# A change to a kernel

A Trainium2 kernel in raw Bass. Each change is traced through the code before it is run; then its result is given, and at the end why.

## The reference

~~~python
import numpy as np
import jax
import jax.numpy as jnp
def _softmax(x, axis=-1):
    return jax.nn.softmax(x, axis=axis)
def _gelu(x):
    return jax.nn.gelu(x, approximate=True)
def _silu(x):
    return jax.nn.silu(x)
def _sigmoid(x):
    return jax.nn.sigmoid(x)
def _layernorm(x, axis=-1, eps=1e-05):
    m = jnp.mean(x, axis=axis, keepdims=True)
    v = jnp.var(x, axis=axis, keepdims=True)
    return (x - m) / jnp.sqrt(v + eps)
def _scatter_add(tgt, idx, src, axis=0):
    return tgt.at[idx].add(src)
def _segment_sum(src, seg, n):
    return jax.ops.segment_sum(src, seg, n)
kernel_name = 'mk_adj_resnorm_d1_adj_r2_d9d0b1'
def setup_inputs(seed: int=0):
    np.random.seed(seed)
    _w = jnp.asarray
    def _rec_inputs():
        import jax
        import jax.numpy as jnp
        _gk = jax.random.key(seed)
        x = -0.0005207 + 1.001 * jax.random.normal(jax.random.fold_in(_gk, 1), (8192, 128), jnp.float32)
        _a = jax.random.bernoulli(jax.random.fold_in(_gk, 2), 0.000488281, (8192, 8192))
        _a = jnp.logical_or(_a, jnp.swapaxes(_a, -1, -2))
        _a = jnp.logical_or(_a, jnp.eye(8192, dtype=bool))
        _af = _a.astype(jnp.float32)
        adj = _af
        return (x, adj)
    x, adj = _rec_inputs()
    def _L0_gnn_setup():
        import jax, jax.numpy as jnp
        import numpy as np
        NEG_INF = -9000000000000000.0
        NEG_SLOPE = 0.2
        key = jax.random.key(seed)
        k1, k2, k3, k4 = jax.random.split(key, 4)
        N, d_in, d_out = (4096, 128, 128)
        x = jax.random.normal(k1, (N, d_in), dtype=jnp.float32)
        adj = jax.random.randint(k2, (N, N), 0, 2).astype(jnp.float32)
        W = jax.random.normal(k3, (d_in, d_out), dtype=jnp.float32) * (1.0 / np.sqrt(d_in))
        a = jax.random.normal(k4, (2 * d_out,), dtype=jnp.float32) * (1.0 / np.sqrt(2 * d_out))
        return {'x': x, 'adj': adj, 'W': W, 'a': a}
    _L0_gnn_all = _L0_gnn_setup()
    _L0_gnn_in = {k: v for k, v in _L0_gnn_all.items() if k in ('W', 'a')}
    del _L0_gnn_all
    return {'x': x, 'adj': adj, 'L0_gnn_W': _L0_gnn_in['W'], 'L0_gnn_a': _L0_gnn_in['a']}
def reference(x, adj, L0_gnn_W, L0_gnn_a):
    import jax
    import jax.numpy as jnp
    def _L0_gnn_ref(x, adj, W, a):
        import jax, jax.numpy as jnp
        import numpy as np
        NEG_INF = -9000000000000000.0
        NEG_SLOPE = 0.2
        d_out = W.shape[1]
        Wh = x @ W
        e_src = Wh @ a[:d_out]
        e_dst = Wh @ a[d_out:]
        e = jax.nn.leaky_relu(e_src[:, None] + e_dst[None, :], NEG_SLOPE)
        N = Wh.shape[0]
        mask = (adj > 0) | jnp.eye(N, dtype=bool)
        e = jnp.where(mask, e, NEG_INF)
        alpha = jax.nn.softmax(e, axis=1)
        h = alpha @ Wh
        return h
    x = _layernorm(x + _L0_gnn_ref(x, adj, L0_gnn_W, L0_gnn_a), axis=-1)
    return x
_drawn_inputs = setup_inputs
def setup_inputs(seed=0):
    import zlib
    import numpy as np
    out = dict(_drawn_inputs(seed))
    spreads = {}
    factors = {}
    for name, (base, spread) in spreads.items():
        noise = np.random.default_rng([zlib.crc32(name.encode()), seed]).standard_normal(out[name].shape)
        drawn = base * np.exp(spread * noise) if base else spread * noise
        out[name] = jnp.asarray(drawn.astype(out[name].dtype))
    for name, factor in factors.items():
        out[name] = (out[name] * factor).astype(out[name].dtype)
    return out
~~~

## The kernel

This version passes the check below. Parts that the changes do not touch are left out, as marked.

~~~python
import concourse.bass as bass
from concourse import mybir
from contextlib import ExitStack
def gat_resnorm_kernel(nc: bass.Bass, x_dram: bass.AP, adj_dram: bass.AP, w_dram: bass.AP, a_dram: bass.AP,
# ... lines 5 to 10 stand in the diff
    AX = mybir.AxisListType
    P = 128
    N, D = x_dram.shape
    SLOPE = 0.2
# ... lines 15 to 55 stand in the diff
        x_sb = sb("x_sb", [P, NG, G, D], fp32)
        xt = sb("xt", [P, XT, GR], fp32)
        w_ext = sb("w_ext", [P, D + 2], fp32)
        wt = sb("wt", [P, D], fp32)
        a_sb = sb("a_sb", [P, 2], fp32)
        ident = sb("ident", [P, P], fp32)
        st = sb("st", [P, 2, RT], fp32)
        tmax_p = sb("tmax_p", [P, 1], fp32)
        tneg_p = sb("tneg_p", [P, 1], fp32)
        tneg = sb("tneg", [P, 1], fp32)
        wide = sb("wide", [P, 1], i32)
        above = sb("above", [P, RT], fp32)
        den = sb("den", [P, G], fp32)
        tmax = sb("tmax", [P, 1], fp32)
        shift8 = sb("shift8", [P, 1], fp32)
        shift2 = sb("shift2", [P, 1], fp32)
        q = sb("q", [P, RT], fp32)
# ... lines 73 to 79 stand in the diff
        rden = sb("rden", [P, G], fp32)
        y = sb("y", [P, G, D], fp32)
        stats = sb("stats", [P, G, 6], fp32)
        mv = sb("mv", [P, G, 2], fp32)
        eps_sb = sb("eps_sb", [P, 1], fp32)
# ... lines 85 to 92 stand in the diff
        w_max = sb("w_max", [P, 3], fp32)
        w_exp = sb("w_exp", [P, 1], fp32)
        w_add = sb("w_add", [P, 1], fp32)
        w_den = sb("w_den", [P, 3], fp32)
        w_px = sb("w_px", [P, D], fp32)
        w_pxt = sb("w_pxt", [P, D], fp32)
        w_y = sb("w_y", [P, D], fp32)
        w_o = sb("w_o", [P, D], fp32)
        w_mean = sb("w_mean", [P, 2], fp32)
        w_sq = sb("w_sq", [P, D], fp32)
        w_var = sb("w_var", [P, 1], fp32)
        w_std = sb("w_std", [P, 2], fp32)
        tr = [ctx.enter_context(nc.psum_tensor(f"tr{k}", [P, 512], fp32)) for k in range(TR)]
# ... lines 106 to 114 stand in the diff
        diag_in = sem("diag_in")
        adj_in = [sem(f"adj_in{k}") for k in range(AR)]
        zeroed = sem("zeroed")
        ident_ready = sem("ident_ready")
        consts_ready = sem("consts_ready")
        wt_psum = sem("wt_psum")
        wt_ready = sem("wt_ready")
        wa_psum = sem("wa_psum")
        wext_ready = sem("wext_ready")
        xt_psum = sem("xt_psum")
        xt_ready = sem("xt_ready")
        wh_psum = sem("wh_psum")
        st_ready = sem("st_ready")
        tmaxp_ready = sem("tmaxp_ready")
        tmax_ready = sem("tmax_ready")
        shift_ready = sem("shift_ready")
        v_ready = sem("v_ready")
        q_ready = sem("q_ready")
        above_ready = sem("above_ready")
        rhocol_ready = sem("rhocol_ready")
        tneg_step = sem("tneg_step")
        tnegp_ready = sem("tnegp_ready")
        tneg_ready = sem("tneg_ready")
        wide_ready = sem("wide_ready")
        self_step = sem("self_step")
        ones_ready = sem("ones_ready")
        whv_ready = sem("whv_ready")
        rho_psum = sem("rho_psum")
        rho_ready = sem("rho_ready")
        rho_t_psum = sem("rho_t_psum")
        rho_rows_ready = sem("rho_rows_ready")
# ... lines 146 to 152 stand in the diff
        acc_taken = sem("acc_taken")
        den_ready = sem("den_ready")
        rden_ready = sem("rden_ready")
        y_ready = sem("y_ready")
        stats_ready = sem("stats_ready")
        var_ready = sem("var_ready")
        std_ready = sem("std_ready")
        rstd_ready = sem("rstd_ready")
        o_ready = sem("o_ready")
        o_out = sem("o_out")
        w_tnext_ready = sem("w_tnext_ready")
# ... lines 164 to 169 stand in the diff
        w_nums = sem("w_nums")
        w_tr = sem("w_tr")
        w_copied = sem("w_copied")
        w_mult = sem("w_mult")
        w_px_ready = sem("w_px_ready")
        w_pxt_psum = sem("w_pxt_psum")
        w_pxt_ready = sem("w_pxt_ready")
        w_h = sem("w_h")
        w_var_ready = sem("w_var_ready")
        w_std_ready = sem("w_std_ready")
        w_o_ready = sem("w_o_ready")
        w_out = sem("w_out")
# ... lines 182 to 225 stand in the diff
            pool.wait_ge(zeroed, 1)
# ... lines 227 to 236 stand in the diff
            pool.wait_ge(acc_taken, FIRST)
            pool.wait_ge(ones_ready, 1)
            pool.wait_ge(v_ready, 1)
            for k in range(0, RT, VC):
                piece = whv[:, k:k + VC, 0:DE]
                nc.gpsimd.tensor_tensor(piece, piece, v[:, k:k + VC].unsqueeze(2).broadcast_to([P, VC, DE]),
                                        ALU.mult).then_inc(whv_ready, 1)
            pool.wait_ge(tnegp_ready, 1)
            nc.gpsimd.partition_all_reduce(tneg[:, :], tneg_p[:, :], P,
                                           bass.bass_isa.ReduceOp.max).then_inc(tneg_ready, 1)
        @block.scalar
        def _(act):
            act.dma_start(w_ext[:, 0:D], w_dram).then_inc(w_in, 16)
            with nc.allow_non_contiguous_dma(reason="a_src and a_dst as columns"):
                act.dma_start(a_sb[:, :], a_dram.rearrange("(k p) -> p k", p=P)).then_inc(a_in, 16)
            def copy_xt(g):
                act.wait_ge(xt_psum, g + 1)
                if g >= XT:
                    act.wait_ge(wh_psum, (g - XT + 1) * (G // WB))
# ... lines 256 to 272 stand in the diff
            act.wait_ge(shift_ready, 1)
            act.wait_ge(st_ready, 1)
            act.wait_ge(above_ready, 1)
            nc.scalar.activation(rho_col[:, 0:RT], above[:, :], ACT.Exp, scale=-(1.0 - SLOPE)).then_inc(rhocol_ready, 1)
            nc.scalar.activation(v[:, :], st[:, 1, :], ACT.Exp, bias=shift2[:, :], scale=SLOPE).then_inc(v_ready, 1)
            nc.scalar.activation(q[:, :], st[:, 1, :], ACT.Exp, bias=shift8[:, :],
# ... lines 279 to 288 stand in the diff
            act.wait_ge(wide_ready, 1)
            is_wide = act.value_load(wide[0:1, 0:1], min_val=0, max_val=1)
            with act.If(is_wide > 0):
                with act.Fori(0, RT) as r:
                    act.wait_ge(w_scores, r + 1)
                    nc.scalar.activation(e_row, e_row, ACT.Exp, bias=w_max[:, 2:3], accum_out=w_den[:, 0:1])
                    nc.scalar.activation(w_exp[:, :], w_self[:, 1:2], ACT.Exp, bias=w_max[:, 2:3]).then_inc(w_nums, 1)
                    for k in range(RT):
                        act.wait_ge(w_tr, r * RT + (k + 1))
                        if k >= PR:
                            act.wait_ge(w_mult, r * RT + (k - PR + 1))
                        nc.scalar.copy(pt[:, k % PR, 0:P], tr[k % TR][:, 0:P]).then_inc(w_copied, 1)
                    act.wait_ge(w_pxt_psum, r + 1)
                    nc.scalar.copy(w_pxt[:, :], tr[0][:, 0:P]).then_inc(w_pxt_ready, 1)
                    act.wait_ge(w_var_ready, r + 1)
                    nc.scalar.activation(w_std[:, 0:1], w_var[:, :], ACT.Sqrt, scale=1.0 / D,
                                         bias=eps_sb[:, :]).then_inc(w_std_ready, 1)
        @block.vector
        def _(dve):
            nc.vector.memset(rho_col[:, RT:P], 0.0)
            nc.vector.memset(eps_sb[:, :], EPS).then_inc(consts_ready, 1)
            dve.wait_ge(wt_psum, 1)
            nc.vector.tensor_copy(wt[:, :], rho_ps[:, 0:D]).then_inc(wt_ready, 1)
            dve.wait_ge(w_in, 16)
            dve.wait_ge(wa_psum, 1)
            nc.vector.tensor_copy(w_ext[:, D:D + 2], acc[0][:, 0:2]).then_inc(wext_ready, 1)
            with dve.Fori(0, FIRST // G) as b:
                for k in range(G):
                    dve.wait_ge(wh_psum, b * G + (k + 1))
                    nc.vector.tensor_copy(whv[:, bass.ds(b * (G * WB) + k * WB, WB), :],
                                          acc_wh[k]).then_inc(acc_taken, 1)
            dve.wait_ge(acc_taken, FIRST)
            nc.vector.reduce_max(tmax_p[:, :], whv[:, :, D + 1], AX.X).then_inc(tmaxp_ready, 1)
            nc.vector.tensor_copy(st[:, :, :], whv[:, :, D:D + 2].rearrange("p t k -> p k t")).then_inc(st_ready, 1)
            dve.wait_ge(st_ready, 1)
            nc.vector.memset(whv[:, :, D:D + 1], 1.0).then_inc(ones_ready, 1)
            dve.wait_ge(tmax_ready, 1)
            nc.vector.tensor_scalar(shift8[:, :], tmax[:, :], -(1.0 - SLOPE), None, ALU.mult)
            nc.vector.tensor_scalar(shift2[:, :], tmax[:, :], -SLOPE, None, ALU.mult).then_inc(shift_ready, 1)
            nc.vector.tensor_scalar(above[:, :], st[:, 0, :], tmax[:, :], 0.0, ALU.add, ALU.max).then_inc(above_ready, 1)
# ... lines 329 to 347 stand in the diff
                    dve.wait_ge(acc_ready, g * G)
                elif not first:
# ... lines 350 to 356 stand in the diff
                    nc.vector.scalar_tensor_tensor(
                        out=num[:, a, :], in0=whv[:, bass.ds(g * G + a, 1), 0:DE].rearrange("p t d -> p (t d)"),
                        scalar=self_num[:, bass.ds(g * G + a, 1)], in1=acc[a][:, 0:DE],
                        op0=ALU.mult, op1=ALU.add).then_inc(acc_taken, 1)
            def invert_denominators(g):
                dve.wait_ge(acc_taken, g * G + (FIRST + G))
                nc.vector.tensor_scalar(den[:, :], num[:, :, D], TINY, None, ALU.max).then_inc(den_ready, 1)
                dve.wait_ge(den_ready, g + 1)
                nc.vector.reciprocal(rden[:, :], den[:, :]).then_inc(rden_ready, 1)
            def add_residual(g):
                dve.wait_ge(rden_ready, g + 1)
                for a in range(G):
                    nc.vector.scalar_tensor_tensor(out=y[:, a, :], in0=num[:, a, 0:D], scalar=rden[:, a:a + 1],
                                                   in1=x_sb[:, bass.ds(g, 1), a, :].rearrange("p g d -> p (g d)"),
                                                   op0=ALU.mult, op1=ALU.add).then_inc(y_ready, 1)
            def row_stats(g):
                for a in range(G):
                    dve.wait_ge(y_ready, g * G + (a + 1))
                    last = nc.vector.bn_stats(stats[:, a, :], y[:, a, :])
                last.then_inc(stats_ready, 1)
            def row_variances():
                for a in range(G):
                    last = nc.vector.bn_aggr(mv[:, a, :], stats[:, a, :])
                last.then_inc(var_ready, 1)
            def invert_std(g):
                dve.wait_ge(std_ready, g + 1)
                nc.vector.reciprocal(rstd[:, :], std[:, :]).then_inc(rstd_ready, 1)
            def normalise(g):
# ... lines 385 to 398 stand in the diff
            pair(0, 0, True)
            dve.wait_ge(rho_t_psum, 1)
            nc.vector.tensor_copy(rho_rows[:, :], rho_t_ps[0:RT, 0:P]).then_inc(rho_rows_ready, 1)
            self_loops()
            span_of_t()
            with dve.Fori(1, NP) as p:
                pair(0, p, False)
# ... lines 406 to 413 stand in the diff
                    numerators(g, 0, k, False)
                    if k == 1:
                        take_sums(g - 1)
                    elif k == 3:
                        invert_denominators(g - 1)
                    elif k == 4:
                        add_residual(g - 1)
                    elif k == 6:
                        row_stats(g - 1)
                    elif k == 8:
                        row_variances()
                    elif k == PAIR - 2:
# ... lines 426 to 433 stand in the diff
            row_stats(NG - 1)
            dve.wait_ge(stats_ready, NG)
            row_variances()
            invert_std(NG - 1)
            normalise(NG - 1)
            def wide_tile(r):
                own = [0]
                def tied(instruction, least):
# ... lines 442 to 451 stand in the diff
                tied(nc.vector.tensor_tensor(w_t[:, 1:2], w_t[:, 0:1], t_i, ALU.max), base)
                tied(nc.vector.tensor_tensor(w_max[:, 0:1], w_t[:, 1:2], s_i, ALU.add), base)
                tied(nc.vector.scalar_tensor_tensor(out=w_max[:, 1:2], in0=w_max[:, 0:1], scalar=SLOPE,
                                                    in1=w_max[:, 0:1], op0=ALU.mult, op1=ALU.max), base)
                tied(nc.vector.tensor_scalar(w_max[:, 2:3], w_max[:, 1:2], -1.0, None, ALU.mult), base)
                tied(nc.vector.tensor_tensor(w_self[:, 0:1], s_i, t_i, ALU.add), base)
                tied(nc.vector.scalar_tensor_tensor(out=w_self[:, 1:2], in0=w_self[:, 0:1], scalar=SLOPE,
                                                    in1=w_self[:, 0:1], op0=ALU.mult, op1=ALU.max), base)
                tied(nc.vector.tensor_scalar(e_row, e_row, s_i, None, ALU.add), base)
                nc.vector.scalar_tensor_tensor(out=e_row, in0=e_row, scalar=SLOPE, in1=e_row,
                                               op0=ALU.mult, op1=ALU.max).then_inc(w_scores, 1)
                dve.wait_ge(w_nums, r + 1)
                tied(nc.vector.scalar_tensor_tensor(out=w_add[:, :], in0=adj_ii, scalar=0.0, in1=w_exp[:, :],
                                                    op0=ALU.is_le, op1=ALU.mult), base)
                tied(nc.vector.tensor_tensor(w_den[:, 1:2], w_den[:, 0:1], w_add[:, :], ALU.add), base)
                tied(nc.vector.reciprocal(w_den[:, 2:3], w_den[:, 1:2]), base)
                dve.wait_ge(w_mult, r * RT + RT)
                nc.vector.scalar_tensor_tensor(out=w_px[:, :], in0=x_i, scalar=w_add[:, :], in1=acc[0][:, 0:D],
                                               op0=ALU.mult, op1=ALU.add).then_inc(w_px_ready, 1)
                dve.wait_ge(w_h, r + 1)
                tied(nc.vector.scalar_tensor_tensor(out=w_y[:, :], in0=acc[1][:, 0:D], scalar=w_den[:, 2:3], in1=x_i,
                                                    op0=ALU.mult, op1=ALU.add), base)
                tied(nc.vector.reduce_sum(w_mean[:, 0:1], w_y[:, :], AX.X), base)
                tied(nc.vector.tensor_scalar(w_mean[:, 1:2], w_mean[:, 0:1], 1.0 / D, None, ALU.mult), base)
                tied(nc.vector.tensor_scalar(w_y[:, :], w_y[:, :], w_mean[:, 1:2], None, ALU.subtract), base)
                tied(nc.vector.tensor_tensor(w_sq[:, :], w_y[:, :], w_y[:, :], ALU.mult), base)
                nc.vector.reduce_sum(w_var[:, :], w_sq[:, :], AX.X).then_inc(w_var_ready, 1)
# ... lines 479 to 499 stand in the diff
        @block.tensor
        def _(pe):
            pe.wait_ge(ident_ready, 1)
            pe.wait_ge(w_in, 16)
# ... lines 504 to 510 stand in the diff
                    last = nc.tensor.transpose(tr[g % TR][:, a * P:(a + 1) * P], x_sb[:, g, a, :], ident[:, :])
                last.then_inc(xt_psum, 1)
            def project_x(g):
                pe.wait_ge(xt_ready, g + 1)
                for a in range(G):
                    k = (g * G + a) // WB
                    if k >= G and a % WB == 0:
                        pe.wait_ge(acc_taken, k - G + 1)
                    last = nc.tensor.matmul(acc_wh[k % G][:, a % WB, :], xt[:, g % XT, a * P:(a + 1) * P],
                                            w_ext[:, :], start=True, stop=True)
                    if a % WB == WB - 1:
                        last.then_inc(wh_psum, 1)
            transpose_x(0)
            pe.wait_ge(wt_ready, 1)
            pe.wait_ge(a_in, 16)
            nc.tensor.matmul(acc[0][:, 0:2], wt[:, :], a_sb[:, :], start=True, stop=True).then_inc(wa_psum, 1)
            pe.wait_ge(wext_ready, 1)
            for g in range(NG):
# ... lines 529 to 550 stand in the diff
                            pe.wait_ge(acc_taken, (g - 1) * G + (FIRST + a + 1))
                        mm = nc.tensor.matmul(
                            acc[a][:, 0:DE], pt[:, k % PR, a * P:(a + 1) * P],
                            whv[:, bass.ds(p * PAIR + k, 1), 0:DE].rearrange("p t d -> p (t d)"),
                            start=first and k == 0, stop=last and k == PAIR - 1)
                        if last and k == PAIR - 1:
# ... lines 557 to 565 stand in the diff
                                           rho_col[:, a:a + 1].broadcast_to([P, P]), ident[:, :])
# ... lines 567 to 581 stand in the diff
                with pe.Fori(0, NG) as c:
                    pe.wait_ge(w_tnext_ready, c + 1)
                    for a in range(G):
# ... lines 585 to 603 stand in the diff
                    pe.wait_ge(w_pxt_ready, r + 1)
                    nc.tensor.matmul(acc[1][:, 0:D], w_pxt[:, :], w_ext[:, 0:D], start=True, stop=True).then_inc(w_h, 1)
_INS = ["x", "adj", "L0_gnn_W", "L0_gnn_a"]
_OUTS = [((8192, 128), "float32")]
def kernel(**inputs):
    import numpy as _np
    import concourse.bacc as _bacc
    from concourse import mybir as _mybir
    from concourse.bass_utils import run_bass_kernel_spmd as _run
    nc = _bacc.Bacc("TRN2", target_bir_lowering=False, num_devices=1)
    arrays, args = {}, []
    for name in _INS:
        a = _np.ascontiguousarray(inputs[name])
        arrays[f"in_{name}_dram"] = a
        args.append(nc.dram_tensor(f"in_{name}_dram", a.shape, _mybir.dt.from_np(a.dtype), kind="ExternalInput").ap())
    for i, (shape, dtype) in enumerate(_OUTS):
        dt = _mybir.dt.from_np(_np.dtype(dtype))
        args.append(nc.dram_tensor(f"out_{i}_dram", shape, dt, kind="ExternalOutput").ap())
# ... lines 622 to 624 left out
~~~

## The check

Each version is built for the chip and then run in the instruction-level simulator with its race detector on. The run must end, and the outputs must be finite and agree with the reference within bounds. A version can fail by a data race, a semaphore race, a deadlock, NaN or inf, wrong values, a read of memory that it has not written, or a refusal by the build. The simulator fills memory that was never written with NaN and refuses most reads of bytes that still belong to an earlier tile.

## Change 1, to the kernel above

~~~diff
--- before.py
+++ after.py
@@ -5,6 +5,7 @@
                        out_dram: bass.AP):
     fp32 = mybir.dt.float32
     i32 = mybir.dt.int32
+    u32 = mybir.dt.uint32
     u8 = mybir.dt.uint8
     ALU = mybir.AluOpType
     ACT = mybir.ActivationFunctionType
@@ -15,41 +16,50 @@
     EPS = 1e-5
     RT = N // P
     G = 4
+    Q = 4
+    S = P // Q
     GR = G * P
     NG = RT // G
-    CH = 1024
+    H = 2
+    CH = Q * G * H * S
+    CQ = CH // Q
     CT = CH // P
     NC = N // CH
     PAIR = 2 * CT
     NP = NC // 2
     AR = 4
-    MR = 2
-    PK = 4
+    WORDS = GR
+    WG = NC * H
+    MR = 4
+    MT = 2
     TR = 2
     PR = 4
-    LEAD = TR - 1
-    BC = CT // PK
     XT = 4
     WB = 2
     FIRST = RT // WB
     X_PIECES = [0, 1, 2, 4, 8, NG]
     DE = D + 1
-    VC = 8
+    VC = 4
     RANGE = 40.0
     TINY = 1e-30
     LOW = -1e30
     MASK_SCALE = 2.0 ** -23
-    x_tiles = x_dram.rearrange("(g p a) d -> p g a d", p=P, a=G)
-    out_tiles = out_dram.rearrange("(g p a) d -> p g a d", p=P, a=G)
-    adj_tiles = adj_dram.rearrange("(g p a) j -> p g a j", p=P, a=G)
+    nodes = dict(b=Q, a=G, h=H, r=S)
+    x_rows = x_dram.rearrange("(n b a h r) d -> r n b h a d", **nodes)
+    out_rows = out_dram.rearrange("(n b a h r) d -> r n b h a d", **nodes)
+    adj_rows = adj_dram.rearrange("(n b a h r) j -> r n h (b a) j", **nodes)
+    adj_tile_rows = adj_dram.rearrange("(n b a h r) j -> r n b h a j", **nodes)
+    def quadrant(b):
+        return slice(b * S, (b + 1) * S)
     ctx = ExitStack()
     with ctx:
         def sb(name, shape, dt):
             return ctx.enter_context(nc.sbuf_tensor(name, shape, dt))
         def sem(name):
             return ctx.enter_context(nc.semaphore(name))
-        adj_sb = sb("adj_sb", [P, AR, G, CH], fp32)
-        mask_sb = sb("mask_sb", [P, MR, G, CH], u8)
+        adj_sb = sb("adj_sb", [P, AR, Q * G, CQ], fp32)
+        mask_sb = sb("mask_sb", [P, MR, WORDS * G], u8)
+        mask_t = sb("mask_t", [P, MT, WORDS], u32)
         rho = sb("rho", [P, N], fp32)
         whv = sb("whv", [P, RT, D + 2], fp32)
         pt = sb("pt", [P, PR, GR], fp32)
@@ -73,7 +83,7 @@
         v = sb("v", [P, RT], fp32)
         rho_col = sb("rho_col", [P, P], fp32)
         rho_rows = sb("rho_rows", [RT, P], fp32)
-        diag = sb("diag", [P, NG, G, 1], fp32)
+        diag = sb("diag", [P, RT], fp32)
         top = sb("top", [P, RT], fp32)
         self_num = sb("self_num", [P, RT], fp32)
         num = sb("num", [P, G, DE], fp32)
@@ -85,8 +95,9 @@
         std = sb("std", [P, G], fp32)
         rstd = sb("rstd", [P, G], fp32)
         o_sb = sb("o_sb", [P, G, D], fp32)
-        e_row = adj_sb[:, 0:2, :, :].rearrange("p s g c -> p (s g c)")
-        t_row = adj_sb[:, 2:4, :, :].rearrange("p s g c -> p (s g c)")
+        e_row = adj_sb[:, 0:2, :, :].rearrange("p s m c -> p (s m c)")
+        t_row = adj_sb[:, 2:4, :, :].rearrange("p s m c -> p (s m c)")
+        w_x = rho.rearrange("p (k d) -> p k d", d=D)
         t_next = sb("t_next", [P, G], fp32)
         w_t = sb("w_t", [P, 2], fp32)
         w_self = sb("w_self", [P, 2], fp32)
@@ -106,9 +117,9 @@
         acc = [ctx.enter_context(nc.psum_tensor(f"acc{a}", [P, 512], fp32)) for a in range(G)]
         rho_ps = ctx.enter_context(nc.psum_tensor("rho_ps", [P, 512], fp32))
         rho_t_ps = ctx.enter_context(nc.psum_tensor("rho_t_ps", [P, 512], fp32))
-        rho_dram = nc.dram_tensor("rho_rows_dram", (RT, P), fp32, kind="Internal").ap()
+        rho_dram = nc.dram_tensor("rho_dram", (RT, P), fp32, kind="Internal").ap()
         acc_wh = [t[:, :].rearrange("p (w c) -> p w c", w=WB)[:, :, 0:D + 2] for t in acc]
-        tr_mask = [[t[:, :].bitcast(u8).rearrange("p (i h) -> p i h", h=PK)[:, :, h] for h in range(PK)] for t in tr]
+        mask_bytes = [mask_t[:, k, :].bitcast(u8).rearrange("p (i a) -> p i a", a=G) for k in range(MT)]
         x_in = [sem(f"x_in{k}") for k in range(len(X_PIECES) - 1)]
         w_in = sem("w_in")
         a_in = sem("a_in")
@@ -146,7 +157,7 @@
         rho_out = sem("rho_out")
         rho_in = sem("rho_in")
         mask_ready = sem("mask_ready")
-        tr_ready = sem("tr_ready")
+        mask_t_ready = sem("mask_t_ready")
         pt_ready = sem("pt_ready")
         pt_used = sem("pt_used")
         acc_ready = sem("acc_ready")
@@ -164,6 +175,7 @@
         w_spread = sem("w_spread")
         w_trow_ready = sem("w_trow_ready")
         w_free = sem("w_free")
+        w_x_in = sem("w_x_in")
         w_in_adj = sem("w_in_adj")
         w_own = sem("w_own")
         w_scores = sem("w_scores")
@@ -182,44 +194,64 @@
         block = ctx.enter_context(nc.Block())
         @block.sync
         def _(sp):
-            def load_adj(g, c):
-                sp.dma_start(adj_sb[:, c % AR, :, :],
-                             adj_tiles[:, bass.ds(g, 1), :, c * CH:(c + 1) * CH]).then_inc(adj_in[c % AR], 16)
-            def store(g):
-                sp.wait_ge(o_ready, g + 1)
-                sp.dma_start(out_tiles[:, bass.ds(g, 1), :, :], o_sb[:, :, :]).then_inc(o_out, 16)
+            def load_adj(n, h, c):
+                for b in range(Q):
+                    sp.dma_start(adj_sb[quadrant(b), c % AR, :, :],
+                                 adj_rows[:, bass.ds(n, 1), h, :, c * CH + b * CQ:c * CH + (b + 1) * CQ]
+                                 ).then_inc(adj_in[c % AR], 16)
+            def spread_rho(n, h):
+                sp.dma_start(rho[:, bass.ds((n * H + h) * GR, GR)],
+                             rho_dram[bass.ds((n * H + h) * G, G), :].rearrange("a i -> (a i)").unsqueeze(0)
+                             .broadcast_to([P, GR])).then_inc(rho_in, 16)
+            def store(n, h):
+                sp.wait_ge(o_ready, n * H + (h + 1))
+                for b in range(Q):
+                    sp.dma_start(out_rows[:, bass.ds(n, 1), b, h, :, :], o_sb[quadrant(b), :, :]).then_inc(o_out, 16)
+            def group(n, h):
+                spread_rho(n, h)
+                for c in range(NC):
+                    sp.wait_ge(mask_ready, n * (H * WG) + (h * WG + (c - AR + 1) * H))
+                    load_adj(n, h, c)
             for k in range(len(X_PIECES) - 1):
-                r = slice(X_PIECES[k], X_PIECES[k + 1])
-                sp.dma_start(x_sb[:, r, :, :], x_tiles[:, r, :, :]).then_inc(x_in[k], 16)
+                for g in range(X_PIECES[k], X_PIECES[k + 1]):
+                    for b in range(Q):
+                        sp.dma_start(x_sb[quadrant(b), g, :, :], x_rows[:, g // H, b, g % H, :, :]).then_inc(x_in[k], 16)
             for c in range(NC):
                 if c == AR:
                     sp.wait_ge(rho_rows_ready, 1)
                     sp.dma_start(rho_dram, rho_rows[:, :]).then_inc(rho_out, 16)
-                if c == AR + 1:
-                    sp.wait_ge(rho_out, 16)
-                    sp.dma_start(rho[:, GR:N],
-                                 rho_dram[G:RT, :].rearrange("t p -> (t p)").unsqueeze(0).broadcast_to([P, N - GR])
-                                 ).then_inc(rho_in, 16)
                 if c >= AR:
-                    sp.wait_ge(mask_ready, (c - AR + 1) * G)
-                load_adj(0, c)
-            with sp.Fori(1, NG) as g:
-                for c in range(NC):
-                    sp.wait_ge(mask_ready, g * (NC * G) + (c - AR + 1) * G)
-                    load_adj(g, c)
-                store(g - 1)
-            store(NG - 1)
-            sp.wait_ge(o_out, 16 * NG)
+                    sp.wait_ge(mask_ready, (c - AR + 1) * H)
+                load_adj(0, 0, c)
+            sp.wait_ge(rho_out, 16)
+            for h in range(1, H):
+                group(0, h)
+                store(0, h - 1)
+            with sp.Fori(1, NG // H) as n:
+                for h in range(H):
+                    group(n, h)
+                    if h == 0:
+                        store(n - 1, H - 1)
+                    else:
+                        store(n, h - 1)
+            store(NG // H - 1, H - 1)
+            sp.wait_ge(o_out, 16 * Q * NG)
             sp.wait_ge(wide_ready, 1)
             is_wide = sp.value_load(wide[0:1, 0:1], min_val=0, max_val=1)
             with sp.If(is_wide > 0):
-                with sp.Fori(0, NG) as g:
-                    for a in range(G):
-                        sp.wait_ge(w_free, g * G + (a + 1))
-                        sp.dma_start(e_row, adj_tiles[:, bass.ds(g, 1), a, :]).then_inc(w_in_adj, 16)
-                        sp.wait_ge(w_o_ready, g * G + (a + 1))
-                        sp.dma_start(out_tiles[:, bass.ds(g, 1), a, :], w_o[:, :]).then_inc(w_out, 16)
-                sp.wait_ge(w_out, 16 * RT)
+                sp.dma_start(w_x, x_dram.rearrange("(k p) d -> p k d", p=P)).then_inc(w_x_in, 16)
+                with sp.Fori(0, NG // H) as n:
+                    for k in range(H * G):
+                        h, a = k // G, k % G
+                        sp.wait_ge(w_free, n * (H * G) + (k + 1))
+                        for b in range(Q):
+                            sp.dma_start(e_row[quadrant(b), :],
+                                         adj_tile_rows[:, bass.ds(n, 1), b, h, a, :]).then_inc(w_in_adj, 16)
+                        sp.wait_ge(w_o_ready, n * (H * G) + (k + 1))
+                        for b in range(Q):
+                            sp.dma_start(out_rows[:, bass.ds(n, 1), b, h, a, :],
+                                         w_o[quadrant(b), :]).then_inc(w_out, 16)
+                sp.wait_ge(w_out, 16 * Q * RT)
         @block.gpsimd
         def _(pool):
             nc.gpsimd.memset(ident[:, :], 0.0).then_inc(zeroed, 1)
@@ -227,10 +259,11 @@
             nc.gpsimd.affine_select(out=ident[:, :], in_=ident[:, :], compare_op=ALU.not_equal, fill=1.0, base=0,
                                     pattern=[[-1, P]], channel_multiplier=1).then_inc(ident_ready, 1)
             with nc.allow_non_contiguous_dma(reason="the diagonal of adj"):
-                for a in range(G):
-                    pool.dma_start(diag[:, :, a, :],
-                                   bass.AP(tensor=adj_dram.tensor, offset=a * (N + 1),
-                                           ap=[[G * (N + 1), P], [GR * (N + 1), NG], [1, 1]])).then_inc(diag_in, 16)
+                for k in range(Q * H * G):
+                    b, h, a = k // (H * G), k // G % H, k % G
+                    pool.dma_start(diag[quadrant(b), h * G + a:RT:H * G],
+                                   bass.AP(tensor=adj_dram.tensor, offset=(((b * G + a) * H + h) * S) * (N + 1),
+                                           ap=[[N + 1, S], [CH * (N + 1), NG // H], [1, 1]])).then_inc(diag_in, 16)
             pool.wait_ge(tmaxp_ready, 1)
             nc.gpsimd.partition_all_reduce(tmax[:, :], tmax_p[:, :], P,
                                            bass.bass_isa.ReduceOp.max).then_inc(tmax_ready, 1)
@@ -256,17 +289,24 @@
                 nc.scalar.copy(xt[:, g % XT, :], tr[g % TR][:, :]).then_inc(xt_ready, 1)
             for g in range(NG - G):
                 copy_xt(g)
-            act.wait_ge(adj_in[0], 16)
-            for a in range(G):
-                copy_xt(NG - G + a)
-                nc.scalar.activation(mask_sb[:, 0, a, :], adj_sb[:, 0, a, :].bitcast(i32), ACT.Relu,
-                                     scale=MASK_SCALE).then_inc(mask_ready, 1)
-            def mask(g, c, first):
-                act.wait_ge(adj_in[c % AR], g * (16 * NC // AR) + 16 * (c // AR + 1))
-                if not (first and c < MR):
-                    act.wait_ge(tr_ready, g * (NC * BC) + (c - MR + 1) * BC)
-                nc.scalar.activation(mask_sb[:, c % MR, :, :], adj_sb[:, c % AR, :, :].bitcast(i32),
-                                     ACT.Relu, scale=MASK_SCALE).then_inc(mask_ready, G)
+            act.wait_ge(adj_in[0], 16 * Q)
+            def mask(slot, w, rows=slice(0, Q * G)):
+                return nc.scalar.activation(
+                    mask_sb[:, (slot * H + w) % MR, :].rearrange("p (m r a) -> p m r a", r=S, a=G)[:, rows, :, :],
+                    adj_sb[:, slot, :, :].bitcast(i32).rearrange("p m (a h r) -> p h m r a", a=G, h=H)[:, w, rows, :, :],
+                    ACT.Relu, scale=MASK_SCALE)
+            for k in range(G):
+                copy_xt(NG - G + k)
+                half = Q * G // 2
+                last = mask(0, k // 2, slice(k % 2 * half, k % 2 * half + half))
+                if k % 2 == 1:
+                    last.then_inc(mask_ready, 1)
+            def mask_chunk(g, c, first):
+                act.wait_ge(adj_in[c % AR], g * (16 * Q * NC // AR) + 16 * Q * (c // AR + 1))
+                for w in range(H):
+                    if not (first and c * H + w < MR):
+                        act.wait_ge(mask_t_ready, g * WG + (c * H + w - MR + 1))
+                    mask(c % AR, w).then_inc(mask_ready, 1)
             def std_of(g):
                 act.wait_ge(var_ready, g + 1)
                 nc.scalar.activation(std[:, :], mv[:, :, 1], ACT.Sqrt, bias=eps_sb[:, :]).then_inc(std_ready, 1)
@@ -279,10 +319,10 @@
                                  scale=1.0 - SLOPE).then_inc(q_ready, 1)
             act.wait_ge(consts_ready, 1)
             for c in range(1, NC):
-                mask(0, c, True)
+                mask_chunk(0, c, True)
             with act.Fori(1, NG) as g:
                 for c in range(NC):
-                    mask(g, c, False)
+                    mask_chunk(g, c, False)
                     if c == 2:
                         std_of(g - 1)
             std_of(NG - 1)
@@ -329,19 +369,28 @@
             dve.wait_ge(q_ready, 1)
             def self_loops():
                 dve.wait_ge(rhocol_ready, 1)
+                dve.wait_ge(diag_in, 16 * Q * H * G)
                 nc.vector.tensor_tensor(top[:, :], rho_col[:, 0:RT], q[:, :], ALU.max).then_inc(self_step, 1)
                 dve.wait_ge(self_step, 1)
-                dve.wait_ge(diag_in, 16 * G)
-                nc.vector.scalar_tensor_tensor(out=self_num[:, :], in0=diag.rearrange("p g a o -> p (g a o)"),
+                nc.vector.scalar_tensor_tensor(out=self_num[:, :], in0=diag[:, :],
                                                scalar=0.0, in1=top[:, :],
                                                op0=ALU.is_le, op1=ALU.mult).then_inc(self_step, 1)
             def span_of_t():
                 nc.vector.tensor_reduce(tneg_p[:, :], st[:, 1, :], AX.X, ALU.min).then_inc(tneg_step, 1)
                 dve.wait_ge(tneg_step, 1)
                 nc.vector.tensor_scalar(tneg_p[:, :], tneg_p[:, :], -1.0, None, ALU.mult).then_inc(tnegp_ready, 1)
-            def numerators(g, p, k, first):
-                if k % PK == 0:
-                    dve.wait_ge(tr_ready, g * (NC * BC) + p * (2 * BC) + (k // PK + 1))
+            def transpose_mask(g, p, w, first):
+                dve.wait_ge(mask_ready, g * WG + p * (2 * H) + (w + 1))
+                if not (first and w < MT):
+                    dve.wait_ge(pt_ready, g * RT + p * PAIR + (w - MT + 1) * G)
+                nc.vector.transpose(mask_t[:, w % MT, :].rearrange("p (a b i) -> p b a i", a=G, b=Q),
+                                    mask_sb[:, w % MR, :].bitcast(u32).rearrange("p (b a r) -> p b a r", a=G, b=Q)
+                                    ).then_inc(mask_t_ready, 1)
+            def numerators(g, p, k, first, final=False):
+                if k % G == 0:
+                    dve.wait_ge(mask_t_ready, g * WG + p * (2 * H) + (k // G + 1))
+                if k % G == 1 and not (final and k + G > PAIR):
+                    transpose_mask(g, p, k // G + 1, first)
                 if not isinstance(p, int) or k >= PR:
                     dve.wait_ge(pt_used, g * (RT - 1) + p * PAIR + (k - PR + 1))
                 elif k == PR - 1 and not first:
@@ -350,7 +399,7 @@
                     dve.wait_ge(pt_used, (g - 1) * (RT - 1) + (RT + k - PR + 1))
                 nc.vector.scalar_tensor_tensor(
                     out=pt[:, k % PR, :], in0=rho[:, bass.ds(g * GR, GR)], scalar=q[:, bass.ds(p * PAIR + k, 1)],
-                    in1=tr_mask[k // PK % TR][k % PK], op0=ALU.max, op1=ALU.min).then_inc(pt_ready, 1)
+                    in1=mask_bytes[k // G % MT][:, :, k % G], op0=ALU.max, op1=ALU.min).then_inc(pt_ready, 1)
             def take_sums(g):
                 for a in range(G):
                     dve.wait_ge(acc_ready, g * G + (a + 1))
@@ -385,14 +434,15 @@
                 dve.wait_ge(rstd_ready, g + 1)
                 dve.wait_ge(var_ready, g + 1)
                 if not isinstance(g, int) or g > 0:
-                    dve.wait_ge(o_out, g * 16)
+                    dve.wait_ge(o_out, g * (16 * Q))
                 for a in range(G):
                     last = nc.vector.tensor_scalar(o_sb[:, a, :], y[:, a, :], mv[:, a, 0:1], rstd[:, a:a + 1],
                                                    ALU.subtract, ALU.mult)
                 last.then_inc(o_ready, 1)
-            def pair(g, p, first):
+            def pair(g, p, first, final=False):
                 for k in range(PAIR):
-                    numerators(g, p, k, first)
+                    numerators(g, p, k, first, final)
+            transpose_mask(0, 0, 0, True)
             dve.wait_ge(rho_psum, 1)
             nc.vector.tensor_copy(rho[:, 0:GR], rho_ps[:, :]).then_inc(rho_ready, 1)
             dve.wait_ge(rho_ready, 1)
@@ -406,8 +456,8 @@
             dve.wait_ge(tneg_ready, 1)
             nc.vector.tensor_scalar(wide[:, :], tneg[:, :], tmax[:, :], RANGE, ALU.add, ALU.is_ge).then_inc(wide_ready, 1)
             dve.wait_ge(self_step, 2)
-            dve.wait_ge(rho_in, 16)
-            with dve.Fori(1, NG) as g:
+            def first_pair(g):
+                dve.wait_ge(rho_in, g * 16)
                 for k in range(PAIR):
                     if k == 8:
                         dve.wait_ge(stats_ready, g)
@@ -426,8 +476,14 @@
                         invert_std(g - 1)
                     elif k == PAIR - 1:
                         normalise(g - 1)
+            with dve.Fori(1, NG - 1) as g:
+                first_pair(g)
                 with dve.Fori(1, NP) as p:
                     pair(g, p, False)
+            first_pair(NG - 1)
+            with dve.Fori(1, NP - 1) as p:
+                pair(NG - 1, p, False)
+            pair(NG - 1, NP - 1, False, True)
             take_sums(NG - 1)
             invert_denominators(NG - 1)
             add_residual(NG - 1)
@@ -442,10 +498,10 @@
                     own[0] += 1
                     instruction.then_inc(w_own, 1)
                     dve.wait_ge(w_own, least + own[0])
-                s_i, t_i, adj_ii = st[:, 0, bass.ds(r, 1)], st[:, 1, bass.ds(r, 1)], diag_flat[:, bass.ds(r, 1)]
+                s_i, t_i, adj_ii = st[:, 0, bass.ds(r, 1)], st[:, 1, bass.ds(r, 1)], diag[:, bass.ds(r, 1)]
                 x_i = x_sb.rearrange("p g a d -> p (g a) d")[:, bass.ds(r, 1), :].rearrange("p t d -> p (t d)")
                 base = r * W_OWN
-                dve.wait_ge(w_in_adj, r * 16 + 16)
+                dve.wait_ge(w_in_adj, r * (16 * Q) + 16 * Q)
                 tied(nc.vector.tensor_scalar(e_row, e_row, 0.0, LOW, ALU.is_le, ALU.mult), base)
                 tied(nc.vector.tensor_tensor(e_row, e_row, t_row, ALU.add), base)
                 tied(nc.vector.reduce_max(w_t[:, 0:1], e_row, AX.X), base)
@@ -479,21 +535,23 @@
                 dve.wait_ge(w_std_ready, r + 1)
                 tied(nc.vector.reciprocal(w_std[:, 1:2], w_std[:, 0:1]), base)
                 nc.vector.tensor_scalar(w_o[:, :], w_y[:, :], w_std[:, 1:2], None, ALU.mult).then_inc(w_o_ready, 1)
-                dve.wait_ge(w_out, r * 16 + 16)
+                dve.wait_ge(w_out, r * (16 * Q) + 16 * Q)
                 dve.sem_inc(w_free, 1)
                 return own[0]
             W_OWN = 19
-            diag_flat = diag.rearrange("p g a o -> p (g a o)")
-            t_row_tiles = t_row.rearrange("p (c w a) -> p c a w", w=P, a=G)
+            t_row_tiles = t_row.rearrange("p (n b a h r) -> p n h a b r", **nodes)
             is_wide = dve.value_load(wide[0:1, 0:1], min_val=0, max_val=1)
             with dve.If(is_wide > 0):
-                dve.wait_ge(o_out, 16 * NG)
-                with dve.Fori(0, NG) as c:
-                    nc.vector.tensor_copy(t_next[:, :], st[:, 1, bass.ds(c * G, G)]).then_inc(w_tnext_ready, 1)
-                    dve.wait_ge(w_spread, c + 1)
-                    nc.vector.tensor_copy(t_row_tiles[:, bass.ds(c, 1), :, :].rearrange("p c a w -> p (c a) w"),
-                                          rho_ps[:, :].rearrange("p (a w) -> p a w", a=G)).then_inc(w_trow_ready, 1)
-                    dve.wait_ge(w_trow_ready, c + 1)
+                dve.wait_ge(o_out, 16 * Q * NG)
+                with dve.Fori(0, NG // H) as n:
+                    for h in range(H):
+                        nc.vector.tensor_copy(t_next[:, :], st[:, 1, bass.ds(n * (H * G) + h * G, G)]
+                                              ).then_inc(w_tnext_ready, 1)
+                        dve.wait_ge(w_spread, n * H + (h + 1))
+                        nc.vector.tensor_copy(t_row_tiles[:, bass.ds(n, 1), h, :, :, :].rearrange("p n a b r -> p (n a) b r"),
+                                              rho_ps.rearrange("p (a b r) -> p a b r", a=G, b=Q)
+                                              ).then_inc(w_trow_ready, 1)
+                        dve.wait_ge(w_trow_ready, n * H + (h + 1))
                 dve.sem_inc(w_free, 1)
                 with dve.Fori(0, RT) as r:
                     assert wide_tile(r) == W_OWN
@@ -504,7 +562,8 @@
             nc.tensor.transpose(rho_ps[:, 0:D], w_ext[:, 0:D], ident[:, :]).then_inc(wt_psum, 1)
             def transpose_x(g):
                 if g in X_PIECES:
-                    pe.wait_ge(x_in[X_PIECES.index(g)], 16)
+                    k = X_PIECES.index(g)
+                    pe.wait_ge(x_in[k], 16 * Q * (X_PIECES[k + 1] - g))
                 if g >= TR:
                     pe.wait_ge(xt_ready, g - TR + 1)
                 for a in range(G):
@@ -529,22 +588,11 @@
                 if g + 1 < NG:
                     transpose_x(g + 1)
                 project_x(g)
-            def transpose_mask(g, p, m):
-                if m % BC == 0:
-                    pe.wait_ge(mask_ready, g * (NC * G) + p * (2 * G) + (m // BC + 1) * G)
-                words = mask_sb[:, m // BC % MR, :, :].bitcast(fp32).rearrange(
-                    "p a (c w r) -> p a c r w", w=P, r=G // PK)[:, :, m % BC // (G // PK), m % (G // PK), :]
-                for a in range(G):
-                    last = nc.tensor.transpose(tr[m % TR][:, a * P:(a + 1) * P], words[:, a, :], ident[:, :])
-                last.then_inc(tr_ready, 1)
-            def pair(g, p, first, last, final, scaled=False):
+            def pair(g, p, first, last, scaled=False):
                 for k in range(PAIR):
                     if scaled and k % VC == 0:
                         pe.wait_ge(whv_ready, p * (PAIR // VC) + (k // VC + 1))
                     n = g * RT + p * PAIR + k
-                    m = k // PK + LEAD
-                    if k % PK == 0 and (m < 2 * BC or not final):
-                        transpose_mask(g, p, m)
                     pe.wait_ge(pt_ready, n + 1)
                     for a in range(G):
                         if first and k == 0:
@@ -557,9 +605,6 @@
                             mm.then_inc(acc_ready, 1)
                         elif a == G - 1:
                             mm.then_inc(pt_used, 1)
-            pe.wait_ge(xt_ready, NG)
-            for m in range(LEAD):
-                transpose_mask(0, 0, m)
             pe.wait_ge(rhocol_ready, 1)
             for a in range(G):
                 last = nc.tensor.transpose(rho_ps[:, a * P:(a + 1) * P],
@@ -567,15 +612,14 @@
             last.then_inc(rho_psum, 1)
             pe.wait_ge(consts_ready, 1)
             nc.tensor.transpose(rho_t_ps[:, 0:P], rho_col[:, :], ident[:, :]).then_inc(rho_t_psum, 1)
-            def group(g, scaled=False, final=False):
-                pair(g, 0, True, False, False, scaled)
+            def group(g, scaled=False):
+                pair(g, 0, True, False, scaled)
                 with pe.Fori(1, NP - 1) as p:
-                    pair(g, p, False, False, False, scaled)
-                pair(g, NP - 1, False, True, final, scaled)
+                    pair(g, p, False, False, scaled)
+                pair(g, NP - 1, False, True, scaled)
             group(0, scaled=True)
-            with pe.Fori(1, NG - 1) as g:
+            with pe.Fori(1, NG) as g:
                 group(g)
-            group(NG - 1, final=True)
             pe.wait_ge(wide_ready, 1)
             is_wide = pe.value_load(wide[0:1, 0:1], min_val=0, max_val=1)
             with pe.If(is_wide > 0):
@@ -585,19 +629,19 @@
                         last = nc.tensor.transpose(rho_ps[:, a * P:(a + 1) * P],
                                                    t_next[:, a:a + 1].broadcast_to([P, P]), ident[:, :])
                     last.then_inc(w_spread, 1)
-                e_tiles = e_row.rearrange("p (c w a) -> p c a w", w=P, a=G)
+                pe.wait_ge(w_x_in, 16)
                 with pe.Fori(0, RT) as r:
                     pe.wait_ge(w_nums, r + 1)
                     for k in range(RT + 1):
                         if k < RT:
                             if k >= TR:
                                 pe.wait_ge(w_copied, r * RT + (k - TR + 1))
-                            nc.tensor.transpose(tr[k % TR][:, 0:P], e_tiles[:, k // G, k % G, :],
+                            nc.tensor.transpose(tr[k % TR][:, 0:P], e_row[:, k * P:(k + 1) * P],
                                                 ident[:, :]).then_inc(w_tr, 1)
                         if k > 0:
                             pe.wait_ge(w_copied, r * RT + k)
                             nc.tensor.matmul(acc[0][:, 0:D], pt[:, (k - 1) % PR, 0:P],
-                                             x_sb[:, (k - 1) // G, (k - 1) % G, :],
+                                             w_x[:, k - 1, :],
                                              start=k == 1, stop=k == RT).then_inc(w_mult, 1)
                     pe.wait_ge(w_px_ready, r + 1)
                     nc.tensor.transpose(tr[0][:, 0:P], w_px[:, :], ident[:, :]).then_inc(w_pxt_psum, 1)
~~~

### Trace

1. The diff, in order.
- Constants: Q=4, S=32, H=2, CH=1024, CQ=256, CT=8, NC=8, PAIR=16, NP=4, WORDS=512, WG=16, MR=4, MT=2, VC=4, with RT=64 and NG=16. Node views are permuted. `mask_t` is new; `adj_sb`, `mask_sb` and `diag` are reshaped.
- `mask_bytes` replaces `tr_mask`; `mask_t_ready` replaces `tr_ready`; `w_x_in` is new.
- SP: four quadrant DMAs per transfer, and rho spread per group. Pool: 32 diagonal DMAs.
- ACT: mask per word block `w`.
- DVE: `transpose_mask`, `numerators`, `first_pair`, and a peeled last pair of the last group.
- PE: mask transposes are removed. The wide branch changes layout.

2. Do the permutations agree? Partition (b',r') of `adj_sb` holds row n·1024+b·256+a·64+h·32+r' at m=(b,a), and columns c·1024+b'·256+a'·64+w·32+r. ACT puts byte a' into word m·32+r. The 32x32 transpose puts that word on partition (b',r) at position a·128+b·32+r'. This is the target order of `x_rows`. Byte a' of word block (c,w) is source tile (2c+w)·4+a', which is k=4·word+byte. The orders agree. The Trainium skill's VectorE page says DVE transposes 32x32 blocks, which is all this layout needs.

3. Adjacency loads. Each slot receives 4·16=64 per chunk, and ACT waits `g*128 + 64*(c//AR+1)`. A slot is loaded again only after `mask_ready`. At g=1, c=0 the wait is 16-6=10, the two words of each of chunks 0 to 4, so slot 0 is free. The first chunk is masked in halves, and `mask_ready` rises on the second half of each word. ACT is a strict FIFO by the ScalarE/TensorE queue notes, and SP needs 2, which covers all halves. All four DMAs of a load must land for the full 64, so partial increments cannot satisfy the wait.

4. Rho spread. Could spread g+1 fill the count waited on for g? `store(g-1)` waits `o_ready >= g`, which follows DVE's `rho_in >= g*16` in `first_pair(g)`, and spread g+1 is issued after that store. Only one is in flight. The DRAM write is covered by `rho_out`. `o_out` similarly uses 64 per group and `normalise` waits for all g·64.

5. Mask buffers. `mask_sb` slot (2c+w)%4 is rewritten after `mask_t_ready >= g*16+2c+w-3`. For w index 4 that is 1, the transpose of word 0. `mask_t` slot w%2 waits `pt_ready >= g*64+p*16+(w-1)*4`; at k=13, w=4 this is 12, and numerators 8..11 used that slot. DVE has by then issued 13 numerators, so the wait can be met. At g=15, p=3, k=13, `k+G > PAIR` skips the transpose of a word that does not exist. Total transposes are 256, equal to the masks.

6. Deadlock at the start? SP holds chunk 4 until `rho_rows_ready`, which follows pair(0,0). That pair transposes w=4 at k=13, needing `mask_ready >= 5`, the first word of chunk 2, already loaded. ACT's wait for it is `mask_t_ready >= 1`. At later groups `std_of(g-1)` stands after chunk 2, six masks, while DVE needs five by k=13. The chain moves.

7. Diagonal: 32 DMAs cover quadrant b, tiles h·4+a stepping by 8. The offset is (b·256+a·64+h·32)(N+1). `diag_in >= 512` is all of them, and each element is named once. Projection: x_in for the last piece is 64·8=512. `whv_ready` counts 16 pieces with VC=4, and PE waits 4p+k//4+1. These hold.

8. Space: `mask_t` adds 4096 bytes; `mask_sb` stays at 8192. The large buffers are 65536+8192+4096+32768+33280+32768+8192+8192=193024. Remaining named tensors are about 14.5 KB even if each small one is padded to 32 bytes. About 207.5 KB stands against about 212,800 bytes.

9. Removed PE blocks. `pe.wait_ge(xt_ready, NG)` guarded `tr`, which the main loop no longer touches; `project_x(15)` already waits `xt_ready >= 16` before the wide branch could reuse it. The rho_ps transposes follow the `wt_ready` wait.

10. The peeled `pair(NG - 1, NP - 1, False, True)`. Until now p was a Python int only as 0. Until now DVE's p was a Python int only as 0. `numerators` branches on this: `if not isinstance(p, int) or k >= PR:` waits `pt_used >= g*(RT-1)+p*PAIR+(k-PR+1)`. For int p and k<4 it takes the other arms: k==3 waits `acc_ready >= g*G`, and k=0..2 wait `pt_used >= (g-1)*(RT-1)+(RT+k-PR+1)`. Those arms are meant for the first pair of a group. With g=15:
- k=0 waits 14·63+61=943
- k=1 waits 944
- k=2 waits 945
- k=3 waits acc_ready 60.

What is needed for k=0: slot 0 was last filled at local n=44 (p=2, k=12), and PE is done with it at `pt_used >= 945+45=990`. For k=1..3 the values are 991, 992 and 993. The values used are those of the end of group 14.

11. Does another wait cover it? The last `pt_used` wait before is p=2, k=15: 945+32+12=989, which covers local n up to 43 only. `mask_t_ready` and `pt_ready` are raised by DVE itself. `mask_ready` comes from ACT, which waits on `mask_t_ready`, `adj_in` and `var_ready`, none tied to these matmuls. `acc_ready >= 60` was met in `first_pair(15)`. So nothing orders DVE's writes of `pt[:, 0..3, :]` at n=48..51 after PE's reads at n=44..47. `pt_ready` orders only the other direction.

12. At k=4 the first arm waits 945+48+1=994, restoring order too late for four slots. The other paths keep their guards: pair(0,0) is truly first, `first_pair` has p=0, and the Fori pairs have a non-int p.

13. Wide branch: `w_x` overlays `rho` after all stores have landed, with `w_x_in` before PE reads it; `w_in_adj` and `w_out` count 64 per row tile. No earlier failure shows.

14. Weighing: layout, counts and space close. The missing write-after-read wait on `pt` is present on every schedule, since no semaphore path exists, and the race detector is on. Wrong values could also follow, but the unordered access should be met first. The forecast is a data race between DVE's numerators and PE's matmuls on `pt` in the last pair.

Verdict before the run: it fails with a data race (chance of passing: 4 in 100).

### Result

The version failed with a data race.

~~~text
RaceCondition: Single-core race (core 0)
WRITE(pt) without proper synchronization with prior op READ(pt) which is PE instruction #4152, but this WRITE is only synchronized with PE instructions through #4151.
Prior Instruction I-3878 :  PE Matmult out=[dt.float32@acc0_set:[[512, 128], [1, 129]]] in=[dt.float32@whv_set:R[PE_tmp_3876][[8320, 128], [1, 129]], dt.float32@pt_set:[[2048, 128], [1, 128]]] start_tensor_calc=False stop_tensor_calc=False tile_size=(128, 128) tile_position=(0, 0) 
Current Instruction I-2670 : DVE TensorScalarPtr wait:S[pt_used]>=943 out=[dt.float32@pt_set:[[2048, 128], [1, 512]]] in=[dt.float32@rho_set+7680:[[8192, 128], [1, 512]], dt.float32@q_set+48:[[64, 128], [1, 1]], dt.uint8@mask_t_set:[[4096, 128], [4, 512]]] op0=AluOpType.max reverse0=False op1=AluOpType.min reverse1=False apply_transpose=False is_tensor_scalar_addr=False is_scalar_tensor_tensor=True is_tensor_tensor_scan=False negate_second_output=False  update:S[pt_ready]++1
~~~

## Trying a fix

Step 10 found it: `q_set+48` and `rho_set+7680` are k=0 of p=3 in g=15, and `pt_used>=943` is its value. The matmul I-3878, PE #4152, still reads slot 0; only #4151 is covered. The guard must treat any p above 0 as a later pair.

~~~diff
--- before.py
+++ after.py
@@ -392,5 +392,5 @@
                 if k % G == 1 and not (final and k + G > PAIR):
                     transpose_mask(g, p, k // G + 1, first)
-                if not isinstance(p, int) or k >= PR:
+                if not isinstance(p, int) or p > 0 or k >= PR:
                     dve.wait_ge(pt_used, g * (RT - 1) + p * PAIR + (k - PR + 1))
                 elif k == PR - 1 and not first:
~~~

The peeled pair now waits `pt_used` at 990 to 993 for k=0..3, so each slot's last matmul has read it. Calls with p=0 keep their arms. PE can raise 1008 in all and the highest wait is 1005, so no deadlock comes from the count. No space is added. The refused write stood in the last pair of the last group, so most of the kernel had already run; the tail could still hide a fault. Chance of passing: 91 in 100.

The patched version passed the check.

The patched version passed: the waits at 990 to 993 let the run end with no race reported; it was not run on a chip. The patch cures the fault. It gives up no part of the change and only the unsafe overlap of those four writes with PE's reads. The other printed DVE calls with an integer p use p=0 and keep their arms, so no other place needs mending.

## Why change 1 failed

A buffer slot that another engine reads may be rewritten only after a wait that covers its last reader, directly or through a chain of waits. The rule comes from the architecture page of the Trainium skill: engines run in parallel and only semaphores order them. In the passing kernel, pairs after the first came from `dve.Fori(1, NP)`, whose p is no Python integer, so they took the right wait. A chip could overwrite `pt` while PE still has to read it (not run).

The trace in hindsight. The forecast was right. Steps 10 and 11 decided it and hold: the first follows the integer p into the wrong arm, and the second shows that no earlier wait covers the reads. The run confirms the missing order at k=0; the slots at k=1 to 3 rest on the same arithmetic. The patched version passed with only this condition changed, which supports the layout, counts and space of steps 2 to 9 in the simulator. Nothing printed shows that the wide branch of step 13 was run.

To carry over. When an iteration is peeled out of a device loop, follow its now-constant index through every helper that branches on the index or on its type, as `isinstance(p, int)` does here, and recompute the waits of the arm it takes against the last reader of each buffer slot.
